# A change to a kernel

A Trainium2 kernel in Tile for eight cores. Each change is traced through the code before it is run; then its result is given, and at the end why.

## The inputs

From the reference program:

~~~python
kernel_name = 'mk_xattn_seq_d1_seqx_r4_661fa9'
~~~

The reference program's inputs, by name, type and shape, before any split over the cores:

~~~text
x: bfloat16 [32, 256, 256]
ctx_768: bfloat16 [32, 256, 192]
L0_xattn_Wq1: bfloat16 [256, 1024]
L0_xattn_Wk1: bfloat16 [256, 1024]
L0_xattn_Wv1: bfloat16 [256, 1024]
L0_xattn_Wo1: bfloat16 [1024, 256]
L0_xattn_bo1: bfloat16 [256]
L0_xattn_Wq2: bfloat16 [256, 1024]
L0_xattn_Wk2: bfloat16 [192, 1024]
L0_xattn_Wv2: bfloat16 [192, 1024]
L0_xattn_Wo2: bfloat16 [1024, 256]
L0_xattn_bo2: bfloat16 [256]
L0_xattn_Wp: bfloat16 [256, 2048]
L0_xattn_bp: bfloat16 [2048]
L0_xattn_W2: bfloat16 [1024, 256]
L0_xattn_b2: bfloat16 [256]
L0_xattn_g1: bfloat16 [256]
L0_xattn_be1: bfloat16 [256]
L0_xattn_g2: bfloat16 [256]
L0_xattn_be2: bfloat16 [256]
L0_xattn_g3: bfloat16 [256]
L0_xattn_be3: bfloat16 [256]
~~~

## The kernel

This version passes the check below.

~~~python
import concourse.bass as bass
from concourse import mybir
from concourse.libnrt import PhysicalAddress, get_dma_mask_from_physical, logical_to_physical_core_id
from concourse.masks import make_identity
ACT = mybir.ActivationFunctionType
ALU = mybir.AluOpType
F32 = mybir.dt.float32
BF = mybir.dt.bfloat16
NB = 4
H = 16
EPS = 1e-5
P = "L0_xattn_"
GROUPS = ((0, 1, 2), (3, 4, 5), (6, 7))
def input_shard_spec():
    c = ("core_a", "core_b", "hbm")
    return {"x": (c, None, None), "ctx_768": (c, None, None)}
def kernel(tc, ins, outs):
    nc = tc.nc
    out = outs[0]
    pe, act, dve, pool, sp = nc.tensor, nc.scalar, nc.vector, nc.gpsimd, nc.sync
    with (
        tc.sbuf_pool(name="const", bufs=1) as cp,
        tc.sbuf_pool(name="work", bufs=2) as wp,
        tc.sbuf_pool(name="att", bufs=2) as ap_,
    ):
        psum = {}
        with tc.block(name="main", schedule_with_timeline_sim=True):
            everyone = [list(range(8))]
            every = cp.tile([128, 8, NB, 512], BF, name="every")
            counts = cp.tile([128, 8], F32, name="counts")
            x_sb = cp.tile([128, NB, 2, 256], BF, name="x_sb")
            c_sb = cp.tile([128, NB, 2, 192], BF, name="c_sb")
            mine = x_sb
            def xload(b):
                sp.dma_start(out=x_sb[:, b], in_=ins["x"][b].rearrange("(t p) d -> p t d", p=128))
            def cload(b):
                sp.dma_start(out=c_sb[:, b], in_=ins["ctx_768"][b].rearrange("(t p) d -> p t d", p=128))
            def wload(name, eng, kp=128, split=1):
                w = ins[P + name]
                K, N = w.shape
                t = cp.tile([kp, K // kp, N], BF, name="w_" + name)
                n = N // split
                for s in range(split):
                    eng.dma_start(out=t[:, :, s * n:(s + 1) * n],
                                  in_=w[:, s * n:(s + 1) * n].rearrange("(k p) n -> p k n", p=kp))
                return t
            def colload(name, n, eng):
                t0 = cp.tile([128, n], BF, name="cb_" + name)
                with nc.allow_non_contiguous_dma(reason="tiny column vectors"):
                    eng.dma_start(out=t0[:], in_=ins[P + name][:].rearrange("(k p) -> p k", p=128))
                t = cp.tile([128, n], F32, name="cf_" + name)
                pool.tensor_copy(t[:], t0[:])
                return t
            def rowload(name, eng):
                t = cp.tile([128, 256], BF, name="rb_" + name)
                eng.dma_start(out=t[:], in_=ins[P + name][:].partition_broadcast(128))
                return t
            xload(0)
            g1, be1 = colload("g1", 2, act), colload("be1", 2, act)
            ident = cp.tile([128, 128], BF, name="ident")
            make_identity(nc, ident[:])
            mhalf = cp.tile([128, 2], F32, name="mhalf")
            dve.memset(mhalf[:], -0.5)
            Wq1 = wload("Wq1", act)
            Wk1 = wload("Wk1", sp)
            Wv1 = wload("Wv1", act)
            xload(1)
            cload(0)
            Wk2 = wload("Wk2", sp, 96)
            Wv2 = wload("Wv2", sp, 96)
            Wo1 = wload("Wo1", sp)
            bo1 = rowload("bo1", sp)
            g2, be2 = colload("g2", 2, sp), colload("be2", 2, sp)
            Wq2 = wload("Wq2", sp)
            xload(2)
            cload(1)
            bo2 = rowload("bo2", sp)
            Wo2 = wload("Wo2", sp)
            g3, be3 = colload("g3", 2, sp), colload("be3", 2, sp)
            xload(3)
            cload(2)
            cload(3)
            Wp = wload("Wp", sp)
            W2 = wload("W2", sp)
            bp = colload("bp", 16, sp)
            b2 = rowload("b2", sp)
            x1s = {}
            xb = cp.tile([128, NB, 2, 256], F32, name="xb")
            x2b = xb
            h3T = cp.tile([128, 2, NB * 256], BF, name="h3T")
            att_in, oTs = {}, {}
            rcs = cp.tile([128, NB, 2, 8, 4], F32, name="rcs")
            def evac(o, i, who):
                if who == "a":
                    act.copy(o, i)
                else:
                    dve.tensor_copy(o, i)
            with tc.psum_pool(name="ps", bufs=1) as ps, tc.manual_schedule(engines={mybir.EngineType.PE}):
                def fill(dt=F32):
                    return psum["fill"](dt)
                psum["fill"] = lambda dt: ps.tile([128, 512 if dt == F32 else 1024], dt, name="f", tag="f", bufs=4)
                def ln_stats(src):
                    mv = wp.tile([128, 2, 2], F32, name="mv", bufs=4)
                    for t in range(2):
                        st = wp.tile([128, 6], F32, name="st", bufs=4)
                        dve.bn_stats(st[:], src[:, t])
                        dve.bn_aggr(mv[:, t], st[:])
                    ve = wp.tile([128, 2], F32, name="ve", bufs=4)
                    rs = wp.tile([128, 2], F32, name="rs", bufs=4)
                    pool.tensor_scalar_add(ve[:], mv[:, :, 1], EPS)
                    pool.tensor_tensor(rs[:], ve[:], mhalf[:], ALU.pow)
                    h = wp.tile([128, 2, 256], BF, name="h", bufs=4)
                    for t in range(2):
                        dve.tensor_scalar(h[:, t], src[:, t], mv[:, t, 0:1], rs[:, t:t + 1], ALU.subtract, ALU.mult)
                    return h
                def ln_T(h, g, be, hT, col0):
                    pt = fill(BF)
                    for k in range(2):
                        for t in range(2):
                            c0 = k * 256 + t * 128
                            pe.transpose(pt[:, c0:c0 + 128], h[:, t, k * 128:(k + 1) * 128], ident[:])
                    for k in range(2):
                        dve.tensor_scalar(hT[:, k, col0:col0 + 256], pt[:, k * 256:(k + 1) * 256],
                                          g[:, k:k + 1], be[:, k:k + 1], ALU.mult, ALU.add)
                def projT(W, rhs, dst):
                    def one(j, who):
                        pt = fill()
                        for m in range(2):
                            mm = 2 * j + m
                            for k in range(2):
                                pe.matmul(pt[:, m * 256:(m + 1) * 256], W[:, k, mm * 128:(mm + 1) * 128], rhs[:, k],
                                          start=(k == 0), stop=(k == 1))
                        evac(dst[:, 2 * j:2 * j + 2].rearrange("p a b -> p (a b)"), pt[:], who)
                    return [(0.525, lambda who, j=j: one(j, who)) for j in range(4)]
                def projV(W, lhs, dst):
                    def one(t, half, who):
                        pt = fill()
                        for k in range(2):
                            pe.matmul(pt[:], lhs[:, k, t * 128:(t + 1) * 128], W[:, k, half * 512:(half + 1) * 512],
                                      start=(k == 0), stop=(k == 1))
                        evac(dst[:, t, half * 8:half * 8 + 8, 0:64], pt[:].rearrange("p (h d) -> p h d", d=64), who)
                    return [(0.525, lambda who, t=t, half=half: one(t, half, who)) for half in range(2) for t in range(2)]
                def newV(name):
                    V = ap_.tile([128, 2, H, 65], BF, name=name)
                    pool.memset(V[:, :, :, 64:65], 1.0)
                    return V
                def stA(b):
                    h = ln_stats(x_sb[:, b])
                    pool.tensor_tensor(xb[:, b, 0], x_sb[:, b, 0], bo1[:], ALU.add)
                    pool.tensor_tensor(xb[:, b, 1], x_sb[:, b, 1], bo1[:], ALU.add)
                    hT = wp.tile([128, 2, 256], BF, name="hT")
                    qT = ap_.tile([128, 8, 256], BF, name="qT")
                    kT = ap_.tile([128, 8, 256], BF, name="kT")
                    V = newV("V")
                    att_in[b, 1] = (qT, kT, V)
                    qs, ks, vs = projT(Wq1, hT, qT), projT(Wk1, hT, kT), projV(Wv1, hT, V)
                    return [(0.26, lambda who: ln_T(h, g1, be1, hT, 0))] + qs + ks + vs
                def stKV2(b):
                    cT = wp.tile([96, 2, 256], BF, name="cT")
                    qT = ap_.tile([128, 8, 256], BF, name="qT2")
                    kT = ap_.tile([128, 8, 256], BF, name="kT2")
                    V = newV("V2")
                    att_in[b, 2] = (qT, kT, V)
                    def ct(who):
                        pt = fill(BF)
                        for t in range(2):
                            for k in range(2):
                                c0 = k * 256 + t * 128
                                pe.transpose(pt[0:96, c0:c0 + 128], c_sb[:, b, t, k * 96:(k + 1) * 96], ident[:])
                        evac(cT[:].rearrange("p a b -> p (a b)"), pt[0:96, 0:512], "v")
                    return [(0.26, ct)] + projT(Wk2, cT, kT) + projV(Wv2, cT, V)
                def oproj(oT, Wo, qt, resid, dst):
                    pt = fill()
                    for c in range(8):
                        pe.matmul(pt[:, 0:256], oT[:, c, qt * 128:(qt + 1) * 128], Wo[:, c], start=(c == 0), stop=(c == 7))
                    dve.tensor_tensor(dst[:, qt], pt[:, 0:256], resid[:, qt], ALU.add)
                def stO1(b):
                    x1 = wp.tile([128, 2, 256], F32, name="x1", bufs=3)
                    hs = {}
                    def o(qt):
                        oproj(oTs[b, 1], Wo1, qt, xb[:, b], x1)
                        if qt == 1:
                            hs["h"] = ln_stats(x1)
                            x1b = wp.tile([128, 2, 256], F32, name="x1b", bufs=3)
                            for t in range(2):
                                pool.tensor_tensor(x1b[:, t], x1[:, t], bo2[:], ALU.add)
                            x1s[b] = x1b
                    return [(1.05, lambda who: o(0)), (1.05, lambda who: o(1))], hs
                def stQ2(b, hs):
                    h2T = wp.tile([128, 2, 256], BF, name="h2T")
                    return [(0.26, lambda who: ln_T(hs["h"], g2, be2, h2T, 0))] + projT(Wq2, h2T, att_in[b, 2][0])
                def stO2(b):
                    x2 = wp.tile([128, 2, 256], F32, name="x2")
                    hs = {}
                    def o(qt):
                        oproj(oTs[b, 2], Wo2, qt, x1s[b], x2)
                        if qt == 1:
                            hs["h"] = ln_stats(x2)
                            for t in range(2):
                                pool.tensor_tensor(x2b[:, b, t], x2[:, t], b2[:], ALU.add)
                    return ([(1.05, lambda who: o(0)), (1.05, lambda who: o(1))],
                            [(0.26, lambda who: ln_T(hs["h"], g3, be3, h3T, b * 256))])
                def du_S(b, layer, j):
                    qT, kT, V = att_in[b, layer]
                    Es = []
                    Ss = [ps.tile([128, 2, 2, 256], F32, name="s", tag="s", bufs=2) for _ in range(2)]
                    for i, S in enumerate(Ss):
                        p = 2 * j + i
                        for kt in range(2):
                            for h in range(2):
                                pe.matmul(S[:, h, kt], kT[64 * h:64 * h + 64, p, kt * 128:(kt + 1) * 128],
                                          qT[64 * h:64 * h + 64, p], start=True, stop=True)
                    for S in Ss:
                        E = ap_.tile([128, 2, 2, 256], BF, name="E", bufs=4)
                        act.activation(E[:].rearrange("p h k q -> p (h k q)"), S[:].rearrange("p h k q -> p (h k q)"),
                                       ACT.Exp, scale=0.125)
                        Es.append(E)
                    return Es
                def du_PV(b, layer, p, E):
                    V = att_in[b, layer][2]
                    pv = ps.tile([128, 512], F32, name="pv", tag="f", bufs=4)
                    for qt in range(2):
                        for h in range(2):
                            c0 = (2 * qt + h) * 65
                            for kt in range(2):
                                pe.matmul(pv[:, c0:c0 + 65], E[:, h, kt, qt * 128:(qt + 1) * 128], V[:, kt, 2 * p + h],
                                          start=(kt == 0), stop=(kt == 1))
                    v3 = pv[:, 0:260].rearrange("p (a d) -> p a d", d=65)
                    rc = rcs[:, b, layer - 1, p]
                    dve.reciprocal(rc, v3[:, :, 64])
                    o = ap_.tile([128, 2, 128], BF, name="o", bufs=4)
                    dve.tensor_tensor(o[:].rearrange("p q (h d) -> p (q h) d", d=64), v3[:, :, 0:64],
                                      rc.unsqueeze(2).broadcast_to([128, 4, 64]), ALU.mult)
                    return pv, o
                def du_T(b, layer, p, pv, o):
                    tt = pv[:, 384:512].bitcast(BF)
                    for qt in range(2):
                        pe.transpose(tt[:, qt * 128:(qt + 1) * 128], o[:, qt], ident[:])
                    dve.tensor_copy(oTs[b, layer][:, p], tt)
                fillq = []
                turn = [0]
                def take(budget, who):
                    i = 0
                    while fillq and budget > 0.2:
                        c, f = fillq.pop(0)
                        f(who[min(i, len(who) - 1)])
                        budget -= c
                        i += 1
                pend = {}
                def finish_T():
                    if "T" in pend:
                        for args in pend.pop("T"):
                            du_T(*args)
                def du(b, layer, j, fills):
                    fillq.extend(fills)
                    per = sum(c for c, _ in fillq)
                    Es = du_S(b, layer, j) if b is not None else None
                    finish_T()
                    prev = pend.pop("E", None)
                    take(per * 0.25, "v")
                    Ts = []
                    if prev:
                        pb, pl, pj, pE = prev
                        Ts.append((pb, pl, 2 * pj, *du_PV(pb, pl, 2 * pj, pE[0])))
                        take(per * 0.25, "a")
                        Ts.append((pb, pl, 2 * pj + 1, *du_PV(pb, pl, 2 * pj + 1, pE[1])))
                    take(100, "av")
                    if Ts:
                        pend["T"] = Ts
                    if Es:
                        pend["E"] = (b, layer, j, Es)
                def slot(b, layer, *fills):
                    if b is not None:
                        oTs[b, layer] = ap_.tile([128, 8, 256], BF, name="oT", bufs=3)
                    for j, f in enumerate(fills):
                        du(b, layer, j, f)
                for i, (c, f) in enumerate(stA(0)):
                    f("av"[i % 2])
                a1, kv0 = stA(1), stKV2(0)
                slot(0, 1, a1[:5], a1[5:9], a1[9:13], kv0[:5])
                a2 = stA(2)
                (o, hs), kv1 = stO1(0), stKV2(1)
                q = stQ2(0, hs)
                slot(1, 1, kv0[5:9], o, a2[:5], q[:3] + a2[5:7])
                o, hs = stO1(1)
                slot(0, 2, q[3:] + a2[7:9], o, a2[9:13], kv1[:5])
                (p, l), a3 = stO2(0), stA(3)
                q = stQ2(1, hs)
                slot(2, 1, kv1[5:9], p, q, a3[:4] + l)
                (o, hs), kv2 = stO1(2), stKV2(2)
                slot(1, 2, a3[4:9], o, a3[9:13], kv2[:5])
                p, l = stO2(1)
                q = stQ2(2, hs)
                kv3 = stKV2(3)
                slot(3, 1, kv2[5:9], q, p, kv3[:5] + l)
                o, hs = stO1(3)
                q = stQ2(3, hs)
                slot(2, 2, kv3[5:7], o, kv3[7:9], q[:3])
                p, l = stO2(2)
                slot(3, 2, q[3:], p, [], l)
                slot(None, 0, [], [])
                p, l = stO2(3)
                for c, f in p:
                    f("v")
                last_ln = l
            ok = wp.tile([128, 512], BF, name="ge", bufs=3)[:, 0:256]
            cnt = wp.tile([128, 1], F32, name="cnt", bufs=1)
            ones = cp.tile([128, 1], F32, name="ones")
            flag = wp.tile([1, 1], mybir.dt.int32, name="flag", bufs=1)
            rflat = rcs[:].rearrange("p a b c d -> p (a b c d)")
            pool.memset(ones[:], 1.0)
            dve.tensor_scalar(ok, rflat, 1e-20, None, ALU.is_ge)
            dve.scalar_tensor_tensor(ok, rflat, 1e20, ok, ALU.is_le, ALU.mult, accum_out=cnt[:])
            with tc.psum_pool(name="ps2", bufs=1, reuse_waits="tile") as ps:
                psum["ps"] = ps
                psum["fill"] = lambda dt: psum["ps"].tile([128, 512 if dt == F32 else 1024], dt, name="py", tag="py", bufs=2)
                def geglu(fT, t0, n, lo):
                    rhs = [h3T[:, k, t0:t0 + n] for k in range(2)]
                    for m in range(8):
                        pg = psum["ps"].tile([128, 512], F32, name="pg", bufs=3)
                        pa = psum["ps"].tile([128, 512], F32, name="pa", bufs=3)
                        for half, pt in ((1, pg), (0, pa)):
                            mm = m + 8 * half
                            for k in range(2):
                                pe.matmul(pt[:, 0:n], Wp[:, k, mm * 128:(mm + 1) * 128], rhs[k], start=(k == 0), stop=(k == 1))
                        ge = wp.tile([128, 512], BF, name="ge", bufs=3)
                        act.activation(ge[:, 0:n], pg[:, 0:n], ACT.Gelu, bias=bp[:, 8 + m:9 + m])
                        dve.scalar_tensor_tensor(fT[:, m, lo:lo + n], pa[:, 0:n], bp[:, m:m + 1], ge[:, 0:n], ALU.add, ALU.mult)
                def down(b, fT, lo, tiles=(0, 1)):
                    pt = psum["ps"].tile([128, 512], F32, name="py", bufs=2)
                    for t in tiles:
                        for c in range(8):
                            pe.matmul(pt[:, t * 256:(t + 1) * 256],
                                      fT[:, c, lo + t * 128:lo + t * 128 + 128], W2[:, c],
                                      start=(c == 0), stop=(c == 7))
                    n = slice(256 * tiles[0], 256 * tiles[-1] + 256)
                    dve.tensor_tensor(mine[:, b].rearrange("p a b -> p (a b)")[:, n], pt[:, n],
                                      x2b[:, b].rearrange("p a b -> p (a b)")[:, n], ALU.add)
                def group(g):
                    fT = ap_.tile([128, 8, 512], BF, name="fT", bufs=1)
                    if g == 0:
                        geglu(fT, 0, 512, 0)
                        down(0, fT, 0)
                        down(1, fT, 256)
                    else:
                        geglu(fT, 512, 256, 0)
                        geglu(fT, 768, 256, 256)
                        down(2, fT, 0)
                        down(3, fT, 256, (0,))
                        down(3, fT, 256, (1,))
                with tc.collective(replica_groups=everyone, shared_outs=[counts[:]], sems=1) as c1:
                    c1.remote_dma_broadcast_einops(counts[:].unsqueeze(2), cnt[:], remote_sem=c1.sems[0], repeat="R p f -> S p R f")
                    c1.wait_inc(c1.sems[0], 16, acquire=[counts[:]])
                    group(0)
                    for c, f in last_ln:
                        f("v")
                    group(1)
                    pf = psum["ps"].tile([128, 512], F32, name="py", bufs=2)
                    total = wp.tile([1, 1], F32, name="total", bufs=1)
                    pe.matmul(pf[0:1, 0:8], ones[:], counts[:], start=True, stop=True)
                    dve.reduce_sum(total[:], pf[0:1, 0:8], axis=mybir.AxisListType.X)
                    dve.tensor_copy(flag[:], total[:])
        PIECES = [(0, 0, 512), (1, 0, 512), (2, 0, 512), (3, 0, 256), (3, 256, 512)]
        def store(b, lo, hi, first):
            o4 = out.rearrange("(r b) (t p) d -> b t p r d", b=NB, p=128)
            for t in range(lo // 256, hi // 256):
                sp.dma_start(out=o4[b, t][:, first:], in_=every[:, first:, b, t * 256:(t + 1) * 256])
        def gather(cc):
            for arm in tc.SwitchCoreId([mybir.EngineType.Pool, mybir.EngineType.SP]):
                r = arm.logical % 8
                phys = [logical_to_physical_core_id(arm.logical - r + q, arm.node_id_4) for q in range(8)]
                to = PhysicalAddress.from_phys(phys[0], node_id=arm.node_id_4)
                masks = [get_dma_mask_from_physical(q, to.phys) for q in phys]
                if r == 0:
                    cc.wait_entry_barrier(synchronizes=[every[:]])
                for sem, (b, lo, hi) in zip(cc.sems, PIECES):
                    if r:
                        cc.remote_dma(every[:, r, b, lo:hi], mine[:, b].rearrange("p t d -> p (t d)")[:, lo:hi],
                                      remote_sem=sem, pid=to.pnc, routing_id=to.rid, dma_engine_mask=masks[r])
                    else:
                        cc.wait_inc(sem, sum(m.bit_count() for m in masks[1:]), acquire=[every[:, 1:, b, lo:hi]])
                        store(b, lo, hi, 1)
        def safe_attention(hq, kvT, Wq, Wk, Wv, V):
            qT = ap_.tile([128, 8, 256], BF, name="qT")
            kT = ap_.tile([128, 8, 256], BF, name="kT")
            for c, f in projT(Wq, hq, qT) + projT(Wk, kvT, kT) + projV(Wv, kvT, V):
                f("v")
            oT = ap_.tile([128, 8, 256], BF, name="oT", bufs=3)
            for p in range(8):
                for qt in range(2):
                    o = ap_.tile([128, 2, 128], BF, name="o", bufs=4)
                    for h in range(2):
                        r = slice(64 * h, 64 * h + 64)
                        S = psum["ps"].tile([128, 512], F32, name="pa", bufs=3)
                        pe.matmul(S[:, 0:256], qT[r, p, qt * 128:(qt + 1) * 128], kT[r, p], start=True, stop=True)
                        nm = wp.tile([128, 2], F32, name="nm", bufs=2)
                        dve.reduce_max(nm[:, 0:1], S[:, 0:256], axis=mybir.AxisListType.X)
                        dve.tensor_scalar(nm[:, 1:2], nm[:, 0:1], -0.125, None, ALU.mult)
                        E = ap_.tile([128, 2, 2, 256], BF, name="E", bufs=4)
                        e, eT = E[:, 0, 0], E[:, 0, 1]
                        act.activation(e, S[:, 0:256], ACT.Exp, scale=0.125, bias=nm[:, 1:2])
                        pt = fill(BF)
                        for kt in range(2):
                            pe.transpose(pt[:, kt * 128:(kt + 1) * 128], e[:, kt * 128:(kt + 1) * 128], ident[:])
                        dve.tensor_copy(eT, pt[:, 0:256])
                        pv = psum["ps"].tile([128, 512], F32, name="pg", bufs=3)
                        for kt in range(2):
                            pe.matmul(pv[:, 0:65], eT[:, kt * 128:(kt + 1) * 128], V[:, kt, 2 * p + h],
                                      start=(kt == 0), stop=(kt == 1))
                        rc = wp.tile([128, 2], F32, name="rc", bufs=2)
                        dve.reciprocal(rc[:, 0:1], pv[:, 64:65])
                        dve.tensor_scalar(o[:, 0, 64 * h:64 * h + 64], pv[:, 0:64], rc[:, 0:1], None, ALU.mult)
                    pt = fill(BF)
                    pe.transpose(pt[:, 0:128], o[:, 0], ident[:])
                    dve.tensor_copy(oT[:, p, qt * 128:(qt + 1) * 128], pt[:, 0:128])
            return oT
        def safe_batch(b):
            xf = wp.tile([128, 2, 256], BF, name="h", bufs=4)
            cf = wp.tile([128, 2, 256], BF, name="h", bufs=4)
            sp.dma_start(out=xf[:], in_=ins["x"][bass.ds(b, 1)].rearrange("o (t p) d -> p (o t) d", p=128))
            sp.dma_start(out=cf[:, :, 0:192], in_=ins["ctx_768"][bass.ds(b, 1)].rearrange("o (t p) d -> p (o t) d", p=128))
            hT = wp.tile([128, 2, 256], BF, name="hT")
            ln_T(ln_stats(xf), g1, be1, hT, 0)
            oT = safe_attention(hT, hT, Wq1, Wk1, Wv1, newV("V"))
            x1 = wp.tile([128, 2, 256], F32, name="x1", bufs=3)
            xr = wp.tile([128, 2, 256], F32, name="x1b", bufs=3)
            for t in range(2):
                dve.tensor_tensor(xr[:, t], xf[:, t], bo1[:], ALU.add)
                oproj(oT, Wo1, t, xr, x1)
            hT = wp.tile([128, 2, 256], BF, name="hT")
            ln_T(ln_stats(x1), g2, be2, hT, 0)
            cT = wp.tile([96, 2, 256], BF, name="cT")
            pt = fill(BF)
            for t in range(2):
                for k in range(2):
                    c0 = k * 256 + t * 128
                    pe.transpose(pt[0:96, c0:c0 + 128], cf[:, t, k * 96:(k + 1) * 96], ident[:])
            dve.tensor_copy(cT[:].rearrange("p a b -> p (a b)"), pt[0:96, 0:512])
            oT = safe_attention(hT, cT, Wq2, Wk2, Wv2, newV("V"))
            x2 = wp.tile([128, 2, 256], F32, name="x2")
            xr = wp.tile([128, 2, 256], F32, name="x1b", bufs=3)
            for t in range(2):
                dve.tensor_tensor(xr[:, t], x1[:, t], bo2[:], ALU.add)
                oproj(oT, Wo2, t, xr, x2)
            hT = wp.tile([128, 2, 256], BF, name="hT")
            ln_T(ln_stats(x2), g3, be3, hT, 0)
            dve.tensor_copy(h3T[:, :, bass.ds(b * 256, 256)], hT[:])
            xr = wp.tile([128, 2, 256], F32, name="x1b", bufs=3)
            for t in range(2):
                dve.tensor_tensor(xr[:, t], x2[:, t], b2[:], ALU.add)
            dve.tensor_copy(x2b[:, bass.ds(b, 1)].rearrange("p o a b -> p (o a) b"), xr[:])
        own = out.rearrange("(r b) (t p) d -> r b p t d", b=NB, p=128)[0]
        for b in range(NB):
            act.dma_start(out=own[b], in_=mine[:, b])
        with tc.collective(replica_groups=everyone, shared_outs=[every[:]], sems=len(PIECES)) as cc:
            gather(cc)
        good = nc.values_load(flag[0:1, 0:1], min_val=0, max_val=262144,
                              skip_runtime_bounds_check_because="a count of at most 262144 table entries")
        with tc.If(good != 262144), tc.psum_pool(name="ps3", bufs=1) as ps:
            psum["ps"] = ps
            with tc.For_i(0, NB, 1) as b:
                safe_batch(b)
            group(0)
            group(1)
            with tc.collective(replica_groups=everyone, shared_outs=[every[:]], sems=1, stream="retry") as c2:
                inc = c2.remote_dma_broadcast_einops(
                    every[:].rearrange("p r b f -> p r (b f)"), mine[:].rearrange("p b t d -> p (b t d)"),
                    remote_sem=c2.sems[0], repeat="R p f -> S p R f")
                c2.wait_inc(c2.sems[0], inc, acquire=[every[:]])
            for b in range(NB):
                store(b, 0, 512, 0)
~~~

## The check

Each version is built for the chip and then run in the instruction-level simulator with its race detector on. The run must end, and the outputs must be finite and agree with the reference within bounds. A version can fail by a data race, a semaphore race, a deadlock, NaN or inf, wrong values, a read of memory that it has not written, or a refusal by the build. The simulator fills memory that was never written with NaN and refuses most reads of bytes that still belong to an earlier tile. Tile gives a tile its slot at its first write; tiles of one tag take their slots in the order in which the code first writes them, while other ready work may be reordered; a deadlock over slots is found when the kernel is built.

## Change 1, to the kernel above

~~~diff
--- before.py
+++ after.py
@@ -33,8 +33,8 @@
             mine = x_sb
             def xload(b):
                 sp.dma_start(out=x_sb[:, b], in_=ins["x"][b].rearrange("(t p) d -> p t d", p=128))
-            def cload(b):
-                sp.dma_start(out=c_sb[:, b], in_=ins["ctx_768"][b].rearrange("(t p) d -> p t d", p=128))
+            def cload(b, eng=sp):
+                eng.dma_start(out=c_sb[:, b], in_=ins["ctx_768"][b].rearrange("(t p) d -> p t d", p=128))
             def wload(name, eng, kp=128, split=1):
                 w = ins[P + name]
                 K, N = w.shape
@@ -56,17 +56,19 @@
                 eng.dma_start(out=t[:], in_=ins[P + name][:].partition_broadcast(128))
                 return t
             xload(0)
+            cload(0, act)
             g1, be1 = colload("g1", 2, act), colload("be1", 2, act)
             ident = cp.tile([128, 128], BF, name="ident")
+            zeros = cp.tile([128, 512], BF, name="zeros")
+            dve.memset(zeros[:], 0.0)
             make_identity(nc, ident[:])
             mhalf = cp.tile([128, 2], F32, name="mhalf")
             dve.memset(mhalf[:], -0.5)
+            Wk2 = wload("Wk2", sp, 96)
             Wq1 = wload("Wq1", act)
             Wk1 = wload("Wk1", sp)
             Wv1 = wload("Wv1", act)
             xload(1)
-            cload(0)
-            Wk2 = wload("Wk2", sp, 96)
             Wv2 = wload("Wv2", sp, 96)
             Wo1 = wload("Wo1", sp)
             bo1 = rowload("bo1", sp)
@@ -174,9 +176,8 @@
                     for c in range(8):
                         pe.matmul(pt[:, 0:256], oT[:, c, qt * 128:(qt + 1) * 128], Wo[:, c], start=(c == 0), stop=(c == 7))
                     dve.tensor_tensor(dst[:, qt], pt[:, 0:256], resid[:, qt], ALU.add)
-                def stO1(b):
+                def stO1(b, hs):
                     x1 = wp.tile([128, 2, 256], F32, name="x1", bufs=3)
-                    hs = {}
                     def o(qt):
                         oproj(oTs[b, 1], Wo1, qt, xb[:, b], x1)
                         if qt == 1:
@@ -185,21 +186,20 @@
                             for t in range(2):
                                 pool.tensor_tensor(x1b[:, t], x1[:, t], bo2[:], ALU.add)
                             x1s[b] = x1b
-                    return [(1.05, lambda who: o(0)), (1.05, lambda who: o(1))], hs
+                    return [(1.05, lambda who: o(0)), (1.05, lambda who: o(1))]
                 def stQ2(b, hs):
                     h2T = wp.tile([128, 2, 256], BF, name="h2T")
                     return [(0.26, lambda who: ln_T(hs["h"], g2, be2, h2T, 0))] + projT(Wq2, h2T, att_in[b, 2][0])
-                def stO2(b):
+                def stO2(b, hs):
                     x2 = wp.tile([128, 2, 256], F32, name="x2")
-                    hs = {}
                     def o(qt):
                         oproj(oTs[b, 2], Wo2, qt, x1s[b], x2)
                         if qt == 1:
                             hs["h"] = ln_stats(x2)
                             for t in range(2):
                                 pool.tensor_tensor(x2b[:, b, t], x2[:, t], b2[:], ALU.add)
-                    return ([(1.05, lambda who: o(0)), (1.05, lambda who: o(1))],
-                            [(0.26, lambda who: ln_T(hs["h"], g3, be3, h3T, b * 256))])
+                    return [(1.05, lambda who: o(0)), (1.05, lambda who: o(1)),
+                            (0.26, lambda who: ln_T(hs["h"], g3, be3, h3T, b * 256))]
                 def du_S(b, layer, j):
                     qT, kT, V = att_in[b, layer]
                     Es = []
@@ -237,88 +237,142 @@
                     for qt in range(2):
                         pe.transpose(tt[:, qt * 128:(qt + 1) * 128], o[:, qt], ident[:])
                     dve.tensor_copy(oTs[b, layer][:, p], tt)
-                fillq = []
-                turn = [0]
-                def take(budget, who):
-                    i = 0
-                    while fillq and budget > 0.2:
-                        c, f = fillq.pop(0)
-                        f(who[min(i, len(who) - 1)])
-                        budget -= c
-                        i += 1
+                load = {"a": 0.0, "v": 0.0}
+                def run(item, who=None):
+                    cost, f, kind = item
+                    if kind != "e":
+                        f("v")
+                        load["v"] += {"t": 0.6, "c": 0.4, "o": 0.7}[kind]
+                        return
+                    who = who or min("av", key=lambda e: load[e])
+                    load[who] += 0.48 if who == "a" else 0.6
+                    f(who)
+                SLOTS = [(0, 1), (1, 1), (0, 2), (2, 1), (1, 2), (3, 1), (2, 2), (3, 2)]
+                start = {k: 4 * i for i, k in enumerate(SLOTS)}
+                todo = []
+                def add(release, deadline, units, kind, get):
+                    todo.append([release, deadline, len(todo), units, kind, get])
+                issued = set()
+                lazy = {}
+                def part(key, make, i):
+                    def get():
+                        if key not in lazy:
+                            lazy[key] = make()
+                        return lazy[key][i]
+                    get.key, get.first = key, i == 0
+                    return get
+                def proj_deadlines(s):
+                    return [s - 1, s, s + 1, s + 2], [s, s, s + 2, s + 2]
+                for b in range(NB):
+                    s1, s2 = start[b, 1], start[b, 2]
+                    mk = lambda b=b: stA(b)
+                    r1 = start[b - 2, 1] + 5 if b >= 2 else -9
+                    dk, dv = proj_deadlines(s1)
+                    add(r1 - 1, s1 - 2, 0.5, "t", part(("A", b), mk, 0))
+                    for j in range(4):
+                        add(r1, dk[j], 1, "e", part(("A", b), mk, 1 + j))
+                        add(r1, dk[j], 1, "e", part(("A", b), mk, 5 + j))
+                        add(r1, dv[j], 1, "e", part(("A", b), mk, 9 + j))
+                    mk = lambda b=b: stKV2(b)
+                    r2 = start[b - 2, 2] + 5 if b >= 2 else -9
+                    dk, dv = proj_deadlines(s2)
+                    early = b == 0
+                    add(r2 - 1, -4 if early else s2 - 2, 0.5, "c", part(("K", b), mk, 0))
+                    for j in range(4):
+                        add(r2, -3 if early else dk[j], 1, "e", part(("K", b), mk, 1 + j))
+                        add(r2, dv[j], 1, "e", part(("K", b), mk, 5 + j))
+                    hs = {}
+                    mo = lambda b=b, hs=hs: stO1(b, hs)
+                    mq = lambda b=b, hs=hs, kv=part(("K", b), lambda b=b: stKV2(b), 0): kv() and stQ2(b, hs)
+                    add(s1 + 5, s1 + 5, 2, "o", part(("O", b), mo, 0))
+                    add(s1 + 5, s1 + 5, 2, "o", part(("O", b), mo, 1))
+                    add(s1 + 6, min(s1 + 7, s2 - 2), 0.5, "t", part(("Q", b), mq, 0))
+                    for j in range(4):
+                        add(s1 + 7, s2 + j - 1, 1, "e", part(("Q", b), mq, 1 + j))
+                    hs = {}
+                    mp = lambda b=b, hs=hs: stO2(b, hs)
+                    add(s2 + 5, s2 + 8, 2, "o", part(("P", b), mp, 0))
+                    add(s2 + 5, s2 + 8, 2, "o", part(("P", b), mp, 1))
+                    add(s2 + 7, s2 + 10, 0.5, "t", part(("P", b), mp, 2))
+                order = {"A": 0, "K": 0, "Q": 0, "O": 0, "P": 0}
+                def pick(i, budget):
+                    got = []
+                    while True:
+                        ready = sorted((t for t in todo if t[0] <= i and (t[4] != "e" or t[5].key in issued)), key=lambda t: (t[1], t[2]))
+                        if not ready or (ready[0][1] > i and sum(t[3] for t in got) + ready[0][3] > budget + 0.3):
+                            break
+                        todo.remove(ready[0])
+                        got.append(ready[0])
+                    return got
+                def fills_for(i, last):
+                    units = sum(t[3] for t in todo if t[0] <= last)
+                    got = pick(i, units / (last + 1 - i))
+                    rank = {"e": 0, "o": 1, "c": 2, "t": 2}
+                    got.sort(key=lambda t: rank[t[4]])
+                    return [(t[3], t[5], t[4]) for t in got]
+                def issue(t, who=None):
+                    cost, get, kind = t
+                    issued.add(get.key)
+                    run((cost, get()[1], kind), who)
                 pend = {}
-                def finish_T():
-                    if "T" in pend:
-                        for args in pend.pop("T"):
-                            du_T(*args)
-                def du(b, layer, j, fills):
-                    fillq.extend(fills)
-                    per = sum(c for c, _ in fillq)
-                    Es = du_S(b, layer, j) if b is not None else None
-                    finish_T()
+                def du(spec, fills):
+                    fills = list(fills)
+                    Es = du_S(*spec) if spec else None
+                    if Es:
+                        load["a"] += 1.85
+                    first = [f for f in fills if f[2] == "e"]
+                    def one(who):
+                        if first:
+                            f = first.pop(0)
+                            fills.remove(f)
+                            issue(f, who)
+                        elif any(f[2] == "g" for f in fills):
+                            f = next(f for f in fills if f[2] == "g")
+                            fills.remove(f)
+                            f[1]()
+                    one("v")
+                    for args in pend.pop("T", ()):
+                        du_T(*args)
+                        load["v"] += 0.2
                     prev = pend.pop("E", None)
-                    take(per * 0.25, "v")
                     Ts = []
                     if prev:
                         pb, pl, pj, pE = prev
-                        Ts.append((pb, pl, 2 * pj, *du_PV(pb, pl, 2 * pj, pE[0])))
-                        take(per * 0.25, "a")
-                        Ts.append((pb, pl, 2 * pj + 1, *du_PV(pb, pl, 2 * pj + 1, pE[1])))
-                    take(100, "av")
+                        for k in range(2):
+                            one("a" if k == 0 else None)
+                            Ts.append((pb, pl, 2 * pj + k, *du_PV(pb, pl, 2 * pj + k, pE[k])))
+                            load["v"] += 0.45
+                    for f in fills:
+                        if f[2] == "g":
+                            f[1]()
+                        else:
+                            issue(f)
                     if Ts:
                         pend["T"] = Ts
                     if Es:
-                        pend["E"] = (b, layer, j, Es)
-                def slot(b, layer, *fills):
-                    if b is not None:
-                        oTs[b, layer] = ap_.tile([128, 8, 256], BF, name="oT", bufs=3)
-                    for j, f in enumerate(fills):
-                        du(b, layer, j, f)
-                for i, (c, f) in enumerate(stA(0)):
-                    f("av"[i % 2])
-                a1, kv0 = stA(1), stKV2(0)
-                slot(0, 1, a1[:5], a1[5:9], a1[9:13], kv0[:5])
-                a2 = stA(2)
-                (o, hs), kv1 = stO1(0), stKV2(1)
-                q = stQ2(0, hs)
-                slot(1, 1, kv0[5:9], o, a2[:5], q[:3] + a2[5:7])
-                o, hs = stO1(1)
-                slot(0, 2, q[3:] + a2[7:9], o, a2[9:13], kv1[:5])
-                (p, l), a3 = stO2(0), stA(3)
-                q = stQ2(1, hs)
-                slot(2, 1, kv1[5:9], p, q, a3[:4] + l)
-                (o, hs), kv2 = stO1(2), stKV2(2)
-                slot(1, 2, a3[4:9], o, a3[9:13], kv2[:5])
-                p, l = stO2(1)
-                q = stQ2(2, hs)
-                kv3 = stKV2(3)
-                slot(3, 1, kv2[5:9], q, p, kv3[:5] + l)
-                o, hs = stO1(3)
-                q = stQ2(3, hs)
-                slot(2, 2, kv3[5:7], o, kv3[7:9], q[:3])
-                p, l = stO2(2)
-                slot(3, 2, q[3:], p, [], l)
-                slot(None, 0, [], [])
-                p, l = stO2(3)
-                for c, f in p:
-                    f("v")
-                last_ln = l
-            ok = wp.tile([128, 512], BF, name="ge", bufs=3)[:, 0:256]
-            cnt = wp.tile([128, 1], F32, name="cnt", bufs=1)
-            ones = cp.tile([128, 1], F32, name="ones")
-            flag = wp.tile([1, 1], mybir.dt.int32, name="flag", bufs=1)
-            rflat = rcs[:].rearrange("p a b c d -> p (a b c d)")
-            pool.memset(ones[:], 1.0)
-            dve.tensor_scalar(ok, rflat, 1e-20, None, ALU.is_ge)
-            dve.scalar_tensor_tensor(ok, rflat, 1e20, ok, ALU.is_le, ALU.mult, accum_out=cnt[:])
-            with tc.psum_pool(name="ps2", bufs=1, reuse_waits="tile") as ps:
-                psum["ps"] = ps
-                psum["fill"] = lambda dt: psum["ps"].tile([128, 512 if dt == F32 else 1024], dt, name="py", tag="py", bufs=2)
-                def geglu(fT, t0, n, lo):
+                        pend["E"] = (*spec, Es)
+                warm = fill()
+                for _ in range(9):
+                    pe.matmul(warm[:], zeros[:, 0:128], zeros[:], start=True, stop=True)
+                stA0 = part(("A", 0), lambda: stA(0), 0)
+                stA0()
+                pre = sorted((t for t in todo if t[1] < 0), key=lambda t: (t[1], t[2]))
+                for t in pre:
+                    todo.remove(t)
+                    issue((t[3], t[5], t[4]))
+                n_du = 4 * len(SLOTS)
+                for i, (b, layer) in enumerate(SLOTS):
+                    oTs[b, layer] = ap_.tile([128, 8, 256], BF, name="oT", bufs=3)
+                    for j in range(4):
+                        du((b, layer, j), fills_for(4 * i + j, n_du - 1))
+                for t in [t for t in todo if t[5] and t[1] < start[3, 2] + 5]:
+                    todo.remove(t)
+                    issue((t[3], t[5], t[4]))
+                def geglu(fT, t0, n, lo, ms=range(8)):
                     rhs = [h3T[:, k, t0:t0 + n] for k in range(2)]
-                    for m in range(8):
-                        pg = psum["ps"].tile([128, 512], F32, name="pg", bufs=3)
-                        pa = psum["ps"].tile([128, 512], F32, name="pa", bufs=3)
+                    for m in ms:
+                        pga = psum["s"]()
+                        pg, pa = pga[:, 0].rearrange("p k q -> p (k q)"), pga[:, 1].rearrange("p k q -> p (k q)")
                         for half, pt in ((1, pg), (0, pa)):
                             mm = m + 8 * half
                             for k in range(2):
@@ -327,39 +381,54 @@
                         act.activation(ge[:, 0:n], pg[:, 0:n], ACT.Gelu, bias=bp[:, 8 + m:9 + m])
                         dve.scalar_tensor_tensor(fT[:, m, lo:lo + n], pa[:, 0:n], bp[:, m:m + 1], ge[:, 0:n], ALU.add, ALU.mult)
                 def down(b, fT, lo, tiles=(0, 1)):
-                    pt = psum["ps"].tile([128, 512], F32, name="py", bufs=2)
-                    for t in tiles:
-                        for c in range(8):
-                            pe.matmul(pt[:, t * 256:(t + 1) * 256],
-                                      fT[:, c, lo + t * 128:lo + t * 128 + 128], W2[:, c],
-                                      start=(c == 0), stop=(c == 7))
-                    n = slice(256 * tiles[0], 256 * tiles[-1] + 256)
-                    dve.tensor_tensor(mine[:, b].rearrange("p a b -> p (a b)")[:, n], pt[:, n],
-                                      x2b[:, b].rearrange("p a b -> p (a b)")[:, n], ALU.add)
-                def group(g):
-                    fT = ap_.tile([128, 8, 512], BF, name="fT", bufs=1)
-                    if g == 0:
-                        geglu(fT, 0, 512, 0)
-                        down(0, fT, 0)
-                        down(1, fT, 256)
-                    else:
-                        geglu(fT, 512, 256, 0)
-                        geglu(fT, 768, 256, 256)
-                        down(2, fT, 0)
-                        down(3, fT, 256, (0,))
-                        down(3, fT, 256, (1,))
+                    pts = [psum["fill"](F32) for t in tiles]
+                    for cs in (range(7), (7,)):
+                        for t, pt in zip(tiles, pts):
+                            for c in cs:
+                                pe.matmul(pt[:, 0:256], fT[:, c, lo + t * 128:lo + t * 128 + 128], W2[:, c],
+                                          start=(c == 0), stop=(c == 7))
+                    for t, pt in zip(tiles, pts):
+                        dve.tensor_tensor(mine[:, b, t], pt[:, 0:256], x2b[:, b, t], ALU.add)
+                def newf():
+                    return ap_.tile([128, 8, 512], BF, name="fT", bufs=1)
+                def group1():
+                    fT = newf()
+                    geglu(fT, 512, 256, 0)
+                    geglu(fT, 768, 256, 256, range(4))
+                    down(2, fT, 0)
+                    geglu(fT, 768, 256, 256, range(4, 8))
+                    down(3, fT, 256)
+                psum["s"] = lambda: ps.tile([128, 2, 2, 256], F32, name="s", tag="s", bufs=2)
+                last = [lazy["P", 3][i] for i in range(3)] if ("P", 3) in lazy else [
+                    (t[3], t[5]()[1], t[4]) for t in sorted(todo, key=lambda t: t[2])]
+                fT = newf()
+                g0 = [(2, lambda m=m: geglu(fT, 0, 512, 0, (m,)), "g") for m in range(8)]
+                du(None, g0[:2])
+                du(None, g0[2:4])
+                last[0][1]("v")
+                last[1][1]("v")
+                ok = wp.tile([128, 512], BF, name="ge", bufs=3)[:, 0:256]
+                cnt = wp.tile([128, 1], F32, name="cnt", bufs=1)
+                ones = cp.tile([128, 1], F32, name="ones")
+                flag = wp.tile([1, 1], mybir.dt.int32, name="flag", bufs=1)
+                rflat = rcs[:].rearrange("p a b c d -> p (a b c d)")
+                pool.memset(ones[:], 1.0)
+                dve.tensor_scalar(ok, rflat, 1e-20, None, ALU.is_ge)
+                dve.scalar_tensor_tensor(ok, rflat, 1e20, ok, ALU.is_le, ALU.mult, accum_out=cnt[:])
                 with tc.collective(replica_groups=everyone, shared_outs=[counts[:]], sems=1) as c1:
                     c1.remote_dma_broadcast_einops(counts[:].unsqueeze(2), cnt[:], remote_sem=c1.sems[0], repeat="R p f -> S p R f")
                     c1.wait_inc(c1.sems[0], 16, acquire=[counts[:]])
-                    group(0)
-                    for c, f in last_ln:
-                        f("v")
-                    group(1)
-                    pf = psum["ps"].tile([128, 512], F32, name="py", bufs=2)
+                    for g in g0[4:]:
+                        g[1]()
+                    last[2][1]("v")
+                    down(0, fT, 0)
+                    down(1, fT, 256)
+                    pf = fill()
                     total = wp.tile([1, 1], F32, name="total", bufs=1)
                     pe.matmul(pf[0:1, 0:8], ones[:], counts[:], start=True, stop=True)
                     dve.reduce_sum(total[:], pf[0:1, 0:8], axis=mybir.AxisListType.X)
                     dve.tensor_copy(flag[:], total[:])
+                    group1()
         PIECES = [(0, 0, 512), (1, 0, 512), (2, 0, 512), (3, 0, 256), (3, 256, 512)]
         def store(b, lo, hi, first):
             o4 = out.rearrange("(r b) (t p) d -> b t p r d", b=NB, p=128)
@@ -391,7 +460,7 @@
                     o = ap_.tile([128, 2, 128], BF, name="o", bufs=4)
                     for h in range(2):
                         r = slice(64 * h, 64 * h + 64)
-                        S = psum["ps"].tile([128, 512], F32, name="pa", bufs=3)
+                        S = psum["s"]()[:, 0].rearrange("p k q -> p (k q)")
                         pe.matmul(S[:, 0:256], qT[r, p, qt * 128:(qt + 1) * 128], kT[r, p], start=True, stop=True)
                         nm = wp.tile([128, 2], F32, name="nm", bufs=2)
                         dve.reduce_max(nm[:, 0:1], S[:, 0:256], axis=mybir.AxisListType.X)
@@ -403,7 +472,7 @@
                         for kt in range(2):
                             pe.transpose(pt[:, kt * 128:(kt + 1) * 128], e[:, kt * 128:(kt + 1) * 128], ident[:])
                         dve.tensor_copy(eT, pt[:, 0:256])
-                        pv = psum["ps"].tile([128, 512], F32, name="pg", bufs=3)
+                        pv = fill()
                         for kt in range(2):
                             pe.matmul(pv[:, 0:65], eT[:, kt * 128:(kt + 1) * 128], V[:, kt, 2 * p + h],
                                       start=(kt == 0), stop=(kt == 1))
@@ -457,11 +526,15 @@
         good = nc.values_load(flag[0:1, 0:1], min_val=0, max_val=262144,
                               skip_runtime_bounds_check_because="a count of at most 262144 table entries")
         with tc.If(good != 262144), tc.psum_pool(name="ps3", bufs=1) as ps:
-            psum["ps"] = ps
+            psum["s"] = lambda: ps.tile([128, 2, 2, 256], F32, name="s", tag="s", bufs=2)
+            psum["fill"] = lambda dt: ps.tile([128, 512 if dt == F32 else 1024], dt, name="f", tag="f", bufs=4)
             with tc.For_i(0, NB, 1) as b:
                 safe_batch(b)
-            group(0)
-            group(1)
+            fT = newf()
+            geglu(fT, 0, 512, 0)
+            down(0, fT, 0)
+            down(1, fT, 256)
+            group1()
             with tc.collective(replica_groups=everyone, shared_outs=[every[:]], sems=1, stream="retry") as c2:
                 inc = c2.remote_dma_broadcast_einops(
                     every[:].rearrange("p r b f -> p r (b f)"), mine[:].rearrange("p b t d -> p (b t d)"),
~~~

### Trace

1. Hunks in order.
 - `cload` gains `eng`.
 - Batch 0's context goes on the ScalarE queue, `Wk2` moves earlier, and `zeros` (1 KiB per partition, const pool) appears.
 - `stO1`/`stO2` take `hs` from the caller.
 - The hand list of `slot(...)` calls becomes `todo`, `pick`, `issue` and `du`.
 - `warm` writes one "f" bank.
 - GEGLU moves from pool `ps2` (tags pg, pa, py) into `ps` (tags s, f), inside the manual PE order.
 - `down` uses two banks and splits c into 0..6 and 7.
 - The count exchange moves before `g0[4:]`.
 - The safe path uses "s" and "f" of `ps3`.

2. SBUF space, in bytes per partition, small tiles rounded to 32.
 - Const: every 32768, x_sb 4096, c_sb 3072, counts 32, columns 480, rows 1536, ident 256, mhalf 32, Wq1/Wk1/Wv1 12288, Wk2/Wv2 8192, Wo1/Wo2 8192, Wq2 4096, Wp 8192, W2 4096, xb 8192, h3T 4096, rcs 1024, ones 32. That is 100672, and `zeros` makes 101696.
 - Work: four statistics tags 512, h 4096, hT 2048, cT 2048, x1 6144, x1b 6144, h2T 2048, x2 4096, ge 3072, small 224, giving 30432.
 - Att: four q/k tags 32768, V and V2 16640, E 8192, o 2048, oT 12288, fT 8192, giving 80128.
 - The sum is 212256. The Trainium skill's SBUF page gives about 208 KiB usable, about 212,800. It fits by about 550 bytes, which is thin.

3. PSUM. An "s" tile is 2·2·256·4 = 4096 bytes, two banks, times two bufs: four banks. "f" is one bank times four. The total is eight in `ps`, and eight in `ps3`. `ps2` is gone, and every printed `psum["ps"]` use is replaced by `psum["s"]` or `fill`. The lambdas look up `ps` late, and the conditional block resets both before use.

4. Are q, k and V written before they are read? Starts are (0,1)=0, (1,1)=4, (0,2)=8, (2,1)=12, (1,2)=16, (3,1)=20, (2,2)=24, (3,2)=28.
 - Negative deadlines run first: K0 transpose (-4), four K0 projections (-3), A0 transpose (-2), A0 q0 and k0 (-1). So `du_S` at 0 has heads p=0,1.
 - At trip 0, q1, k1 and V half 0 have deadline 0. All are issued in that `du`, before `du_S` at 1 and PV at 1.
 - V half 1 has deadline s+2, and its first PV is at s+3.
 - An "e" item needs `t[5].key in issued`, so it trails its transpose by a trip. Transposes are due at s-2 and the first "e" at s-1, which agrees.
 - Q0: transpose release 6, deadline min(7,6)=6; projections released at 7, due 7,8,9,10. `du_S` of (0,2) reads them at 8,9,10,11.
 - Q3: transpose 26, projections 27..30, reads 28..31.

5. Does an output projection run before oT is complete? For (0,1), j=3: S at 3, PV at 4, transpose at 5. O0 has release and deadline 5, and "o" is not in `first`, so it runs in the final loop after `pend.pop("T", ())`. P has release s2+5, the same arithmetic. `hs["h"]` is set by the second "o"; in any pick the "o" deadlines precede that of "t", and `rank` keeps o before t.

6. Slot cycles, since PE order is fixed by the code.
 - V(2) is memset when A2 is made, at trip 4 or later. V(0)'s last PV is in trip 4, ahead of the "t" fills. V(3): trip 8, after PV(1,1,3).
 - V2(2) at 12 follows PV(0,2,3); V2(3) at 20 follows PV(1,2,3). K1, made at trip 8 by its own transpose item, takes the second free V2 slot.
 - qT(2) is written from 5; qT(0) is last read at 3. qT2(3) at 27; qT2(1) is last read at 19.
 - cT(2) from 12; cT(0) is done by 10. hT(2) from 4; hT(0) is done by 2. h2T(2) from 18; h2T(0) is done by 10.
 - oT(2,1) is first written at 14 and takes (0,1)'s slot, read at 5. (3,1) at 22 takes (0,2)'s, read by 16. (3,2) at 30 takes (1,2)'s, read by 24.
 - x1b(3) at 25 takes x1b(0)'s slot, free by 16.

7. Can "f" block? Two `pv` tiles stay live from PV to the next trip's transposes, and `one("v")` now comes before those. That makes two live plus one transient of four. The passing code also issued several fills with both `pv` live, so slots come from the free ones. `down` holds two banks when no `pv` is live. E: two per trip, freed a trip later, four bufs. No cycle appears.

8. What is left after trip 31? There `budget` equals all released units, so every released item is taken, including P2's transpose (release 31). Only P3's three items remain (releases 33, 33, 35). Their deadlines 36 and 38 are not below 33, so the drain loop takes nothing. `("P", 3)` is not in `lazy`, so `last` is built from `todo`, three entries in index order.

9. The tail.
 - `du(None, g0[:2])` issues m=0, the transposes of j=2, m=1 and the PVs of j=3. The second call issues m=2, the transposes of j=3 and m=3. Then `last[0]` and `last[1]` read a full oT.
 - GEGLU reads h3T columns 0..511; P1's transpose was due at 26. All rcs entries are written before `ok`.
 - `last[2]` fills columns 768..1023 before `group1`, and columns 512..767 came from P2.
 - `fT` has one buffer; `group1`'s first write waits on `down(1)`, earlier on PE.

10. `down` opens two accumulations at once. Does one start clear the other's bits? The Trainium skill's PSUM page limits the clear to one bank × the written quadrants. Each `pt` is its own bank, so both partial sums survive c=7. In `geglu`, pg and pa are the two separate banks of one "s" tile, 512 fp32 each.

11. The count exchange: each core sends before its PE reaches `pf`, and the send depends on no remote data. `group1` waits behind `pf` only. `zeros` is memset before the warm matmuls, and `warm` is never read.

12. Safe path: `S` and `pv` use "s" and "f"; `newf`, `geglu`, `down` and `group1` all exist by then. Projection lists still hold pairs.

13. Weighing. No ordering or slot fault was found. The riskiest access is V(2)'s memset at trip 4 or later, closed by t/c fills following `du_PV` in the final loop of `du`. The remaining doubt is the SBUF margin of about 550 bytes. The forecast is a pass.

Verdict before the run: it passes the check (chance of passing: 78 in 100).

### Result

The version passed the check.

## Why change 1 passed

A near version read memory that it had not written, or went out of bounds:

~~~text
concourse.bass_interp.WorkerFailure: Worker process crashed during simulation: 1 (exit code 1), 2 (exit code 1), 3 (exit code 1), 4 (exit code 1), 5 (exit code 1), 6 (exit code 1), 7 (exit code 1), 8 (exit code 1)
Worker 1 raised RuntimeError: Attempt to read data for sbuf tensor hT_425 (id: 73) accessed memory that's uninitialized
(The other workers' errors are in this exception's `raised`, and on stderr.)
~~~

From that version to this one:

~~~diff
--- before.py
+++ after.py
@@ -253,4 +253,5 @@
                 def add(release, deadline, units, kind, get):
                     todo.append([release, deadline, len(todo), units, kind, get])
+                issued = set()
                 lazy = {}
                 def part(key, make, i):
@@ -259,4 +260,5 @@
                             lazy[key] = make()
                         return lazy[key][i]
+                    get.key, get.first = key, i == 0
                     return get
                 def proj_deadlines(s):
@@ -297,5 +299,5 @@
                     got = []
                     while True:
-                        ready = sorted((t for t in todo if t[0] <= i), key=lambda t: (t[1], t[2]))
+                        ready = sorted((t for t in todo if t[0] <= i and (t[4] != "e" or t[5].key in issued)), key=lambda t: (t[1], t[2]))
                         if not ready or (ready[0][1] > i and sum(t[3] for t in got) + ready[0][3] > budget + 0.3):
                             break
@@ -311,4 +313,5 @@
                 def issue(t, who=None):
                     cost, get, kind = t
+                    issued.add(get.key)
                     run((cost, get()[1], kind), who)
                 pend = {}
~~~

The tightest place is a transpose and a projection of the same stage falling due close together. `fills_for` sorts by `rank`, with "e" 0 and "t" and "c" 2, so any projection picked in the same trip as its transpose is issued first.

Run by hand, 124.5 units are released by trip 31, a budget of about 3.89 per trip plus 0.3. Trips 0 and 1 take four units each. In trip 2, two batch-0 items and batch 1's transpose (deadline 2) are forced. That makes 2.5 units, and batch 1's first q projection (deadline 3) still fits at 3.5. Without the guard it would run before `ln_T` writes `hT`. It is the first read of an unwritten `hT` in that issue order, which agrees with the `hT_425` of the message; the message does not give the batch or the instruction.

The passing version admits an "e" item only under `t[5].key in issued`. `issued.add(get.key)` runs in `issue`, after the trip's pick, so a projection follows its transpose by a trip. Each transpose is due at least one trip before its first projection, so the delay misses no deadline. The prologue issues in deadline order, each stage's transpose first. The deciding rule, that unwritten memory may as a rule not be read, comes from the check and the message; the order comes from the code.

On a chip. No chip run of this version is shown, and a pass in the simulator leaves that open.

The trace in hindsight. Step 4 decided it: it quotes the `issued` test and matches it to the deadlines. Its s-2 is not exact for every stage: the transposes of K0, Q1 and Q2 fall due earlier, which adds slack for Q1 and Q2, while K0's first projection moves with its transpose to -3. It leaves out that `rank` would put projections ahead of a same-trip transpose, and step 13 names the V(2) memset as riskiest instead.

Step 11 is false: "`group1` waits behind `pf` only". `fT` has `bufs=1`, so its first write also waits for `down(1)`, as step 9 says. The recounted sums hold: 101696 + 30432 + 80128 = 212256 bytes, about 550 below about 212,800; eight PSUM banks; three items left after trip 31. The pass settles the doubt over SBUF space for this build. No step rests on left-out lines.

To carry over. When a hand-written issue order is replaced by a deadline-and-budget picker, run the picker for the first trips, including any later sort inside a trip, and check that each consumer is issued only after its producer.
